# A change to a kernel

A Trainium2 kernel in Tile for eight cores. Each change is traced through the code before it is run; then its result is given, and at the end why.

## The inputs

From the reference program:

~~~python
kernel_name = 'mk_cond_resid_d2_seqx_r4_0ea8bd'
~~~

The reference program's inputs, by name, type and shape, before any split over the cores:

~~~text
x: bfloat16 [2, 1024, 256]
cond_1024: bfloat16 [2, 256]
L0_cond_gate_w: bfloat16 [768, 4]
L0_cond_gate_b: bfloat16 [4]
L0_cond_time_w: bfloat16 [256, 8]
L0_cond_time_b: bfloat16 [8]
L0_cond_ew1: bfloat16 [4, 256, 1024]
L0_cond_eb1: bfloat16 [4, 1024]
L0_cond_ew2: bfloat16 [4, 1024, 256]
L0_cond_eb2: bfloat16 [4, 256]
L0_cond_sw1: bfloat16 [256, 1024]
L0_cond_sb1: bfloat16 [1024]
L0_cond_sw2: bfloat16 [1024, 256]
L0_cond_sb2: bfloat16 [256]
L1_cond_weight: bfloat16 [1, 256, 256, 1]
~~~

## The kernel

This version passes the check below.

~~~python
import concourse.bass as bass
import concourse.tile as tile
from concourse import mybir
from concourse.libnrt import PhysicalAddress, get_dma_mask_from_physical, logical_to_physical_core_id
from concourse.masks import make_identity
F32 = mybir.dt.float32
BF16 = mybir.dt.bfloat16
U32 = mybir.dt.uint32
I32 = mybir.dt.int32
ALU = mybir.AluOpType
ACTF = mybir.ActivationFunctionType
AX = mybir.AxisListType
ET = mybir.EngineType
def input_shard_spec():
    return {"x": ("core_a", None, None), "cond_1024": ("core_a", None)}
def compute(tc, v):
    nc = tc.nc
    sb, ps, res, ident, ti, i4i = v["sb"], v["ps"], v["res"], v["ident"], v["ti"], v["i4i"]
    x, cond, lw = v["x"], v["cond"], v["lw"]
    gw, gb, tw, tb = v["gw"], v["gb"], v["tw"], v["tb"]
    ew1, eb1, ew2, eb2 = v["ew1"], v["eb1"], v["ew2"], v["eb2"]
    sw1, sw2, b1s, b2s, yB, tgb = (v[n] for n in ("sw1", "sw2", "b1s", "b2s", "yB", "tgb"))
    eb1r = v["eb1r"]
    V, S, T, SP = nc.vector, nc.scalar, nc.tensor, nc.sync
    xs = sb.tile([128, 8, 256], BF16, name="xs")
    xt = x[0].rearrange("(p t) d -> p t d", t=8)
    thirds = ((0, 2), (256, 2), (512, 4))
    w1s = [sb.tile([128, 2, 128 * n], BF16, name=f"w1s{c}") for c, n in thirds]
    w2s = [sb.tile([128, n, 256], BF16, name=f"w2s{c}") for c, n in thirds]
    cT = v["cT"]
    twt = sb.tile([128, 2, 8], BF16, name="twt")
    gwt = sb.tile([128, 3, 2, 4], BF16, name="gwt")
    lwt = sb.tile([128, 2, 256], BF16, name="lwt")
    sw1v = sw1.rearrange("(k p) h -> p k h", p=128)
    warm = sb.tile([128, 16], F32, name="warm")
    V.memset(warm[:], 0.0)
    warm2 = sb.tile([128, 16], F32, name="warm2")
    S.activation(warm2[:], warm[:], ACTF.Gelu_apprx_tanh)
    S.dma_start(out=twt[:], in_=tw.rearrange("(p k) m -> p k m", k=2))
    SP.dma_start(out=xs[:, 0:4, :], in_=xt[:, 0:4, :])
    SP.dma_start(out=xs[:, 4:8, :], in_=xt[:, 4:8, :])
    S.dma_start(out=tgb[0:1, 0:8], in_=tb[:].unsqueeze(0))
    SP.dma_start(out=gwt[:], in_=gw.rearrange("(c p k) e -> p c k e", c=3, k=2))
    for w, (c, n) in zip(w1s, thirds):
        SP.dma_start(out=w[:], in_=sw1v[:, :, c : c + 128 * n])
    for w, (c, n) in zip(w2s, thirds):
        SP.dma_start(out=w[:], in_=sw2[c : c + 128 * n, :].rearrange("(p j) d -> p j d", j=n))
    wz = sb.tile([128, 512], BF16, name="wz")
    V.memset(wz[:], 0.0)
    one1 = sb.tile([128, 1], F32, name="one1")
    V.memset(one1[:], 1.0)
    twosb = sb.tile([128, 128], BF16, name="twosb")
    V.memset(twosb[:], 2.0)
    sc0 = sb.tile([128, 8], BF16, name="sc0")
    V.memset(sc0[:], 0.0)
    V.memset(sc0[0:1, 0:4], 1.0)
    gws = sb.tile([128, 4, 6], F32, name="gws")
    gp = sb.tile([128, 4, 8], F32, name="gp")
    V.memset(gp[:], 0.0)
    gr = sb.tile([128, 8], F32, name="gr")
    V.memset(gr[:], 0.0)
    V.memset(gr[0:1, 4:8], -1.0e30)
    ind = sb.tile([128, 8, 4], BF16, name="ind")
    V.memset(ind[:], 1.0)
    hlf = v["hlf"]
    e1 = sb.tile([1, 4], F32, name="e1")
    V.memset(e1[:], 2.718281828459045)
    pid_v = V.partition_id()
    lt = sb.tile([128, 8], F32, name="lt")
    V.tensor_scalar(lt[:], ti[:], 341.0, None, op0=ALU.is_lt)
    V.scalar_tensor_tensor(
        ind[:, :, 1], ti[:], 682.0, lt[:], op0=ALU.is_ge, op1=ALU.add
    )
    V.tensor_scalar(ind[:, :, 2], ti[:], 341.0, None, op0=ALU.is_ge)
    i4 = sb.tile([1, 4], F32, name="i4")
    V.tensor_copy(i4[:], i4i[:])
    wps = ps.tile([128, 512], F32, name="wps0", tag="h", bufs=4)
    def busy(n):
        T.matmul(wps[:, 0:n], lhsT=wz[:, 0:128], rhs=wz[:, 0:n], start=True, stop=True)
    for n in (512,) * 5 + (256,):
        busy(n)
    sps = ps.tile([128, 6], F32, name="sps", tag="m", bufs=2)
    mps = ps.tile([128, 8], F32, name="mps", tag="y", bufs=2)
    lg = ps.tile([1, 8], F32, name="lg", tag="y", bufs=2)
    xo = sb.tile([128, 2, 256], BF16, name="xo")
    xT = sb.tile([128, 2, 256], BF16, name="xT")
    xsv = xs[:].rearrange("p (s q) d -> p s q d", s=2)
    def own(s):
        V.tensor_copy(xo[:, s, :].unsqueeze(1), xsv[:, s, bass.ds(pid_v % 4, 1), :])
    def sums(lo, hi):
        for t, k in (divmod(u, 2) for u in range(lo, hi)):
            T.matmul(
                sps[:, k::2], lhsT=xs[:, t, k::2], rhs=ind[:, t, 0:3],
                start=False, stop=(t == 7 and k == 1),
            )
    def xpose(s):
        xTp = ps.tile([128, 2, 128], BF16, name=f"xTp{s}", tag="h", bufs=4)
        for k in range(2):
            T.transpose(xTp[:, k, :], xo[:, s, k * 128 : (k + 1) * 128], ident[:])
        S.activation(xT[:, :, s * 128 : (s + 1) * 128], xTp[:], ACTF.Copy)
    th = sb.tile([128, 2], F32, name="th")
    S.activation(th[:], cT[:], ACTF.Tanh, scale=0.5)
    sl = sb.tile([128, 2], F32, name="sl")
    slh = sb.tile([128, 2], BF16, name="slh")
    sll = sb.tile([128, 2], BF16, name="sll")
    class Mlp:
        def __init__(self, w1, w2, b1, groups, name):
            self.b1, self.name = b1, name
            self.h = sb.tile([128, 8, 256], BF16, name=f"h{name}")
            self.w1s = [
                w1(c, 128 * n)[:, :, j::n] for c, n in groups for j in range(n)
            ]
            self.w2s = [w2(c, n)[:, j, :] for c, n in groups for j in range(n)]
        def first(self, o, i, tok):
            for k in range(2):
                T.matmul(
                    o, lhsT=self.w1s[i][:, k, :], rhs=xT[:, k, tok],
                    start=(k == 0), stop=(k == 1),
                )
        def gelu(self, hp, i, tok=slice(0, 256)):
            S.activation(
                self.h[:, i, tok], hp, ACTF.Gelu_apprx_tanh, bias=self.b1[:, i : i + 1]
            )
        def up(self, js):
            hp = ps.tile([128, 2, 256], F32, name=f"hp{self.name}{js[0]}", tag="h", bufs=4)
            for u, i in enumerate(js):
                self.first(hp[:, u, :], i, slice(0, 256))
            for u, i in enumerate(js):
                self.gelu(hp[:, u, :], i)
        def down(self, cols=slice(0, 256), tag="y", bufs=2, js=range(8), y=None):
            y = y or [
                ps.tile([128, 512], F32, name=f"y{self.name}{s}{cols.start}", tag=tag, bufs=bufs)
                for s in range(2)
            ]
            w = cols.stop - cols.start
            for i in js:
                for s in range(2):
                    T.matmul(
                        y[s][:, 0:w],
                        lhsT=self.h[:, i, s * 128 : (s + 1) * 128],
                        rhs=self.w2s[i][:, cols],
                        start=(i == 0),
                        stop=(i == 7),
                    )
            return y
    w1sd, w2sd = ({c: t for (c, _), t in zip(thirds, w)} for w in (w1s, w2s))
    msh = Mlp(lambda c, w: w1sd[c][:], lambda c, n: w2sd[c][:], b1s, thirds, "s")
    own(0)
    xpose(0)
    T.matmul(sps[:], lhsT=wz[:, 0:128], rhs=wz[:, 0:6], start=True, stop=False)
    sums(0, 8)
    V.scalar_tensor_tensor(sl[:], th[:], 1.0, cT[:], op0=ALU.add, op1=ALU.mult)
    V.scalar_tensor_tensor(slh[:], th[:], 1.0, cT[:], op0=ALU.add, op1=ALU.mult)
    V.tensor_sub(sll[:], sl[:], slh[:])
    T.matmul(mps[:], lhsT=twosb[:], rhs=sc0[:], start=True, stop=False)
    own(1)
    for part in (slh, sll):
        for k in range(2):
            T.matmul(
                mps[:], lhsT=part[:, k : k + 1].broadcast_to([128, 128]), rhs=twt[:, k, :],
                start=False, stop=False,
            )
    T.matmul(mps[:], lhsT=twosb[:], rhs=tgb[:, 0:8], start=False, stop=True)
    sums(8, 16)
    xpose(1)
    hp = [
        [ps.tile([128, 128], F32, name=f"hps{s}{i}", tag="h", bufs=4) for i in range(2)]
        for s in range(2)
    ]
    tok = [slice(128 * s, 128 * s + 128) for s in range(2)]
    for i in range(2):
        msh.first(hp[0][i][:], i, tok[0])
    for i in range(2):
        msh.gelu(hp[0][i][:], i, tok[0])
    V.tensor_tensor(
        gws[:], gwt[:].rearrange("p c k e -> p e (c k)"),
        mps[:, 0:4].unsqueeze(2).broadcast_to([128, 4, 6]), op=ALU.mult,
    )
    V.tensor_tensor(
        gp[0:1, :, 6:8], tgb[0:1, 8:16].rearrange("p (j e) -> p e j", j=2),
        mps[0:1, :].rearrange("p (j e) -> p e j", j=2), op=ALU.mult,
    )
    for lo, n, count in ((0, 2, 1024.0), (2, 4, 683.0)):
        V.scalar_tensor_tensor(
            gp[:, :, lo : lo + n], sps[:, lo : lo + n].unsqueeze(1).broadcast_to([128, 4, n]),
            1.0 / count, gws[:, :, lo : lo + n], op0=ALU.mult, op1=ALU.mult,
        )
    V.tensor_reduce(gr[:, 0:4], gp[:], axis=AX.X, op=ALU.add)
    T.matmul(lg[:], lhsT=one1[:], rhs=gr[:], start=True, stop=True)
    mx8 = sb.tile([1, 8], F32, name="mx8")
    ix8 = sb.tile([1, 8], U32, name="ix8")
    V.max(out=mx8[:], in_=lg[:])
    V.max_index(out=ix8[:], in_max=mx8[:], in_values=lg[:])
    _, eids = nc.values_load_multi_w_load_instructions(
        ix8[0:1, 0:2], engines=[ET.SP, ET.Pool], min_val=0, max_val=3,
        skip_runtime_bounds_check_because=(
            "max_index over four finite logits and four columns of -1e30 that no top-2 can reach"
        ),
    )
    ew1v = ew1.rearrange("e (k p) h -> p e k h", p=128)
    ew2v = ew2.rearrange("e (i p) d -> p e i d", p=128)
    we = []
    for n, cuts in enumerate(((0, 256, 640, 1024), (0, 512, 1024))):
        w1 = [
            (lo, hi, sb.tile([128, 2, hi - lo], BF16, name=f"w1e{n}{lo}"))
            for lo, hi in zip(cuts, cuts[1:])
        ]
        w2 = [sb.tile([128, 4, 256], BF16, name=f"w2e{n}{f}") for f in range(2)]
        b1 = sb.tile([128, 8], BF16, name=f"b1e{n}")
        b2 = sb.tile([128, 256], BF16, name=f"b2e{n}")
        we.append((w1, w2, b1, b2))
    sel = [bass.ds(e, 1) for e in eids]
    def load_w2(n, f, parts):
        for lo in range(0, 4, 4 // parts):
            hi = lo + 4 // parts
            SP.dma_start(
                out=we[n][1][f][:, lo:hi, :].unsqueeze(1),
                in_=ew2v[:, sel[n], 4 * f + lo : 4 * f + hi, :],
            )
    def expert(n):
        w1, w2, b1, _ = we[n]
        def up(c, width):
            for lo, hi, w in w1:
                if lo <= c < hi:
                    return w[:, :, c - lo : c - lo + width]
        return Mlp(
            up, lambda c, _: w2[c // 512][:, c // 128 % 4 :, :], b1,
            [(128 * i, 1) for i in range(8)], f"e{n}",
        )
    def load_w1(n, pieces):
        for lo, hi, w in we[n][0][pieces]:
            SP.dma_start(out=w[:].unsqueeze(1), in_=ew1v[:, sel[n], :, lo:hi])
    load_w1(0, slice(0, 3))
    load_w1(1, slice(0, 1))
    SP.dma_start(out=lwt[:], in_=lw[0].rearrange("(p s) i one -> p s (i one)", s=2))
    load_w1(1, slice(1, 2))
    load_w2(0, 0, 1)
    sh = sb.tile([1, 4], F32, name="sh")
    V.tensor_scalar(
        sh[:], mx8[:, 0:4], mx8[:, 0:1], 0.5, op0=ALU.subtract, op1=ALU.mult
    )
    for i in range(2):
        msh.first(hp[1][i][:], i, tok[1])
    for i in range(2):
        msh.gelu(hp[1][i][:], i, tok[1])
    msh.up([2, 3])
    msh.up([4, 5])
    bT = sb.tile([128, 4, 8], BF16, name="bT")
    msh.up([6, 7])
    ixf = sb.tile([1, 2], F32, name="ixf")
    V.tensor_copy(ixf[:], ix8[:, 0:2])
    V.transpose(bT[:].rearrange("p e i -> p (e i)"), eb1r[:])
    for n in range(2):
        nc.gpsimd.tensor_copy(we[n][2][:].unsqueeze(1), bT[:, sel[n], :])
    ex = sb.tile([1, 4], F32, name="ex")
    nc.gpsimd.tensor_tensor(ex[:], e1[:], sh[:], op=ALU.pow)
    mq = sb.tile([128, 2, 4], F32, name="mq")
    V.tensor_copy(
        mq[:].unsqueeze(2),
        ind[:].rearrange("p (s q) e -> p s q e", s=2)[:, :, bass.ds(pid_v % 4, 1), :],
    )
    sm = sb.tile([1, 1], F32, name="sm")
    s2 = sb.tile([1, 1], F32, name="s2")
    wk = sb.tile([1, 2], F32, name="wk")
    oh = sb.tile([1, 2, 4], F32, name="oh")
    V.tensor_reduce(sm[:], ex[:], axis=AX.X, op=ALU.add)
    V.tensor_add(s2[:], ex[:, 0:1], ex[:, 1:2])
    V.scalar_tensor_tensor(s2[:], sm[:], 1.0e-8, s2[:], op0=ALU.mult, op1=ALU.add)
    V.reciprocal(s2[:], s2[:])
    V.tensor_scalar(wk[:], ex[:, 0:2], s2[:], None, op0=ALU.mult)
    for n in range(2):
        V.tensor_scalar(
            oh[:, n, :], i4[:], ixf[:, n : n + 1], wk[:, n : n + 1],
            op0=ALU.is_equal, op1=ALU.mult,
        )
    ohB = v["ohB"]
    SP.dma_start(
        out=ohB[:, 0:8],
        in_=oh[:].rearrange("p n e -> p (n e)").unsqueeze(1).broadcast_to([1, 128, 8]),
    )
    for n, e in enumerate(sel):
        SP.dma_start(out=we[n][3][:], in_=eb2[e, :].broadcast_to([128, 256]))
    load_w2(0, 1, 1)
    load_w2(1, 0, 1)
    load_w2(1, 1, 2)
    acc = sb.tile([128, 2, 256], F32, name="acc")
    V.tensor_tensor(
        acc[:], xo[:], b2s[:].unsqueeze(1).broadcast_to([128, 2, 256]), op=ALU.add
    )
    w0 = sb.tile([128, 2, 256], F32, name="w0")
    wy = sb.tile([128, 2, 256], BF16, name="wy")
    ssq = sb.tile([128, 2], F32, name="ssq")
    junk = sb.tile([128, 2, 256], F32, name="junk")
    dn = sb.tile([128, 2], F32, name="dn")
    def square(s):
        V.scalar_tensor_tensor(
            junk[:, s, :], w0[:, s, :], 1.0, w0[:, s, :],
            op0=ALU.mult, op1=ALU.mult, accum_out=ssq[:, s : s + 1],
        )
    def raw(s):
        V.scalar_tensor_tensor(
            w0[:, s, :], lwt[:, s, :], 1.0 / 16.0, yB[:], op0=ALU.mult, op1=ALU.mult
        )
    m0, m1 = expert(0), expert(1)
    ysh = msh.down(js=range(7))
    m0.up([0, 1])
    msh.down(js=[7], y=ysh)
    def plus(s):
        V.tensor_add(acc[:, s, :], ysh[s][:, 0:256], acc[:, s, :])
    plus(0)
    plus(1)
    raw(0)
    raw(1)
    square(0)
    square(1)
    V.tensor_scalar(ssq[:], ssq[:], 1.0e-8, None, op0=ALU.add)
    nc.gpsimd.tensor_tensor(dn[:], ssq[:], hlf[:], op=ALU.pow)
    for jj in range(1, 4):
        m0.up([2 * jj, 2 * jj + 1])
    m1.up([0, 1])
    m1.up([2, 3])
    m1.up([4, 5])
    ck = sb.tile([128, 2, 2], F32, name="ck")
    om = sb.tile([128, 2, 2, 4], F32, name="om")
    for n in range(2):
        V.tensor_tensor(
            om[:, n], mq[:], ohB[:, 4 * n : 4 * n + 4].unsqueeze(1).broadcast_to([128, 2, 4]),
            op=ALU.mult,
        )
    V.tensor_reduce(ck[:], om[:], axis=AX.X, op=ALU.add)
    m1.up([6, 7])
    def bias(n, s):
        V.scalar_tensor_tensor(
            acc[:, s, :], we[n][3][:], ck[:, n, s : s + 1], acc[:, s, :],
            op0=ALU.mult, op1=ALU.add,
        )
    def weight(s):
        V.scalar_tensor_tensor(
            wy[:, s, s::2], w0[:, s, s::2], dn[:, s : s + 1], ident[:], op0=ALU.mult, op1=ALU.add
        )
        V.tensor_scalar(
            wy[:, s, 1 - s :: 2], w0[:, s, 1 - s :: 2], dn[:, s : s + 1], None, op0=ALU.mult
        )
    bias(0, 0)
    weight(0)
    bias(0, 1)
    weight(1)
    bias(1, 0)
    bias(1, 1)
    y0 = m0.down(js=range(6))
    wT = [sb.tile([128, 2, 128], BF16, name=f"wT{s}") for s in range(2)]
    def flip(s, p, k):
        T.transpose(p[:, k, :], wy[:, s, k::2], ident[:])
    wTp0 = ps.tile([128, 2, 128], BF16, name="wTp0", tag="m", bufs=2)
    flip(0, wTp0, 0)
    flip(0, wTp0, 1)
    V.tensor_copy(wT[0][:], wTp0[:])
    m0.down(js=range(6, 8), y=y0)
    accb = sb.tile([128, 256], BF16, name="accb")
    for s, o in enumerate((acc[:, 0, :], accb[:])):
        V.scalar_tensor_tensor(
            o, y0[s][:, 0:256], ck[:, 0, s : s + 1], acc[:, s, :], op0=ALU.mult, op1=ALU.add
        )
    x1 = sb.tile([128, 2, 256], BF16, name="x1")
    ca, cb = slice(0, 192), slice(192, 256)
    def combine(cols, y, s):
        V.scalar_tensor_tensor(
            x1[:, s, cols], y[s][:, 0 : cols.stop - cols.start], ck[:, 1, s : s + 1],
            acc[:, s, cols], op0=ALU.mult, op1=ALU.add,
        )
    def second(o, parts, start=True, stop=True):
        for i, (lhsT, rows) in enumerate(parts):
            T.matmul(o, lhsT=lhsT, rhs=rows, start=(start and i == 0),
                     stop=(stop and i == len(parts) - 1))
    na, nb = 192, 64
    z1 = sb.tile([128, 256], BF16, name="z1")
    def last(cols, y):
        combine(cols, y, 0)
        S.activation(
            z1[:, cols], y[1][:, 0 : cols.stop - cols.start], ACTF.Copy, scale=ck[:, 1, 1:2]
        )
        nc.gpsimd.tensor_tensor(x1[:, 1, cols], accb[:, cols], z1[:, cols], op=ALU.add)
    last(ca, m1.down(ca, "h", 4))
    yb = m1.down(cb, "h", 4)
    op = [ps.tile([128, 512], F32, name=f"op{s}a", tag="m", bufs=2) for s in range(2)]
    opb = [ps.tile([128, 512], F32, name="op0b", tag="y", bufs=2)]
    last(cb, yb)
    def flip1(k, tag, bufs, copy):
        p = ps.tile([128, 128], BF16, name=f"wTp1{k}", tag=tag, bufs=bufs)
        T.transpose(p[:], wy[:, 1, k::2], ident[:])
        copy(wT[1][:, k, :], p[:])
    def on_act(o, i):
        S.activation(o, i, ACTF.Copy)
    halves = [(op[0][:, 0:96], slice(0, 96))]
    halves.append((ps.tile([128, 512], F32, name="op0c", tag="h", bufs=4)[:, 0:96], slice(96, 192)))
    sb_ = opb[0][:, 0:nb]
    for n, (w, rows) in enumerate(((1, accb), (0, x1[:, 0, :]), (1, z1))):
        for o, cols in halves:
            T.matmul(o, lhsT=wT[0][:, w, :], rhs=rows[:, cols], start=(n == 0), stop=(n == 2))
    for (o, cols), copy in zip(halves, (V.tensor_copy, on_act)):
        copy(res[0][:, cols], o)
    flip1(1, "y", 2, V.tensor_copy)
    flip1(0, "h", 4, on_act)
    second(sb_, [(wT[0][:, 1, :], accb[:, cb])], stop=False)
    second(sb_, [(wT[0][:, 0, :], x1[:, 0, cb]), (wT[0][:, 1, :], z1[:, cb])], start=False)
    V.tensor_copy(res[0][:, cb], sb_)
    opb.append(ps.tile([128, 512], F32, name="op1b", tag="y", bufs=2))
    s1 = [(op[1][:, 0:na], ca), (opb[1][:, 0:nb], cb)]
    for o, cols in s1:
        second(o, [(wT[1][:, k, :], x1[:, k, cols]) for k in (1, 0)])
    on_act(res[1][:, ca], s1[0][0])
    V.tensor_copy(res[1][:, cb], s1[1][0])
def kernel(tc: tile.TileContext, ins: dict, outs: list) -> None:
    nc = tc.nc
    x = ins["x"]
    cond = ins["cond_1024"]
    gw, gb = ins["L0_cond_gate_w"], ins["L0_cond_gate_b"]
    tw, tb = ins["L0_cond_time_w"], ins["L0_cond_time_b"]
    ew1, eb1 = ins["L0_cond_ew1"], ins["L0_cond_eb1"]
    ew2, eb2 = ins["L0_cond_ew2"], ins["L0_cond_eb2"]
    sw1, sb1 = ins["L0_cond_sw1"], ins["L0_cond_sb1"]
    sw2, sb2 = ins["L0_cond_sw2"], ins["L0_cond_sb2"]
    lw = ins["L1_cond_weight"]
    out = outs[0]
    with (
        tc.sbuf_pool(name="sb", bufs=1) as sb,
        tc.psum_pool(name="ps", bufs=1) as ps,
        nc.allow_non_contiguous_dma(reason="small operand layouts"),
        tc.manual_schedule(),
    ):
        big = sb.tile([128, 2, 8, 256], BF16, name="big")
        res = [sb.tile([128, 256], BF16, name=f"res{s}") for s in range(2)]
        cT = sb.tile([128, 2], BF16, name="cT")
        nc.gpsimd.dma_start(out=cT[:], in_=cond[0].rearrange("(p k) -> p k", k=2))
        ti = sb.tile([128, 8], I32, name="ti")
        nc.gpsimd.iota(ti[:], [[1, 8]], base=0, channel_multiplier=8)
        i4i = sb.tile([1, 4], I32, name="i4i")
        nc.gpsimd.iota(i4i[:], [[1, 4]], base=0, channel_multiplier=0)
        ident = sb.tile([128, 128], BF16, name="ident")
        make_identity(nc, ident[:])
        tgb = sb.tile([128, 16], BF16, name="tgb")
        nc.vector.memset(tgb[:], 0.0)
        nc.vector.memset(tgb[0:1, 12:16], 1.0)
        nc.gpsimd.dma_start(out=tgb[0:1, 8:12], in_=gb[:].unsqueeze(0))
        b1s = sb.tile([128, 8], BF16, name="b1s")
        nc.gpsimd.dma_start(
            out=b1s[:, 0:4].rearrange("p (g j) -> p g j", g=2),
            in_=sb1[0:512].rearrange("(g p j) -> p g j", g=2, j=2),
        )
        nc.gpsimd.dma_start(out=b1s[:, 4:8], in_=sb1[512:1024].rearrange("(p j) -> p j", j=4))
        eb1r = sb.tile([128, 32], BF16, name="eb1r")
        nc.gpsimd.dma_start(
            out=eb1r[:], in_=eb1.rearrange("e (i k c) -> k (e i) c", k=4, c=32)
        )
        idle = sb.tile([128, 256], F32, name="idle")
        hlf = sb.tile([128, 2], F32, name="hlf")
        nc.gpsimd.memset(hlf[:], -0.5)
        ohB = sb.tile([128, 64], F32, name="ohB")
        nc.gpsimd.memset(ohB[:], 0.0)
        b2s = sb.tile([128, 256], BF16, name="b2s")
        nc.gpsimd.dma_start(out=b2s[:], in_=sb2[:].unsqueeze(0).broadcast_to([128, 256]))
        yB = sb.tile([128, 256], BF16, name="yB")
        nc.gpsimd.dma_start(out=yB[:], in_=cond[:, :].broadcast_to([128, 256]))
        with tc.collective(
            replica_groups=[list(range(8))], shared_outs=[big[:]], sems=6
        ) as cc:
            compute(tc, locals())
            oview = out.rearrange("b (p t) d -> p b t d", t=8)
            sp = nc.sync
            stores = (
                ((0,), (1, 2)), ((1,), (0, 1, 2)), ((0,), (3, 5)), ((1,), (3, 4, 5)),
                ((0, 1), (6,)), ((0, 1), (7,)),
            )
            def sends(rank):
                lead = ((0, 0, 192), (0, 192, 256)) if rank in (1, 2, 4) else ((0, 0, 256),)
                return lead + ((1, 0, 256),)
            for arm in tc.SwitchCoreId([ET.Pool, ET.SP], n=128):
                rank = arm.logical % 8
                root = PhysicalAddress.from_phys(
                    logical_to_physical_core_id(arm.logical - rank, arm.node_id_4),
                    node_id=arm.node_id_4,
                )
                b, q = divmod(rank, 4)
                if rank:
                    mask = get_dma_mask_from_physical(arm.pa.phys, root.phys)
                    for s, lo, hi in sends(rank):
                        if rank in (2, 3) and s:
                            nc.gpsimd.tensor_copy(idle[:, 0:128], res[1][:, 128:256])
                        slot, cols = 4 * s + q, slice(lo, hi)
                        (sem,) = (
                            c for c, (bs, ts) in zip(cc.sems, stores) if b in bs and slot in ts
                        )
                        cc.remote_dma(
                            big[:, b, slot, cols], res[s][:, cols], remote_sem=sem,
                            pid=root.pnc, routing_id=root.rid, dma_engine_mask=mask,
                        )
                else:
                    cc.wait_entry_barrier(synchronizes=[])
                    for s, eng in enumerate((nc.sync, nc.gpsimd)):
                        eng.dma_start(out=oview[:, 0, 4 * s, :], in_=res[s][:])
                    for sem, (bs, ts) in zip(cc.sems, stores):
                        inc = 0
                        for peer_rank, half in ((4 * b + t % 4, t // 4) for b in bs for t in ts):
                            peer = PhysicalAddress.from_phys(
                                logical_to_physical_core_id(
                                    arm.logical + peer_rank, arm.node_id_4
                                ),
                                node_id=arm.node_id_4,
                            )
                            m = get_dma_mask_from_physical(peer.phys, root.phys)
                            inc += sum(s == half for s, _, _ in sends(peer_rank)) * bin(m).count("1")
                        b = slice(bs[0], bs[-1] + 1)
                        t = slice(ts[0], ts[-1] + 1, ts[1] - ts[0] if len(ts) > 1 else 1)
                        cc.wait_inc(sem, inc, acquire=[big[:, b, t, :]])
                        sp.dma_start(out=oview[:, b, t, :], in_=big[:, b, t, :])
~~~

## The check

Each version is built for the chip and then run in the instruction-level simulator with its race detector on. The run must end, and the outputs must be finite and agree with the reference within bounds. A version can fail by a data race, a semaphore race, a deadlock, NaN or inf, wrong values, a read of memory that it has not written, or a refusal by the build. The simulator fills memory that was never written with NaN and refuses most reads of bytes that still belong to an earlier tile. Tile gives a tile its slot at its first write; tiles of one tag take their slots in the order in which the code first writes them, while other ready work may be reordered; a deadlock over slots is found when the kernel is built. The race detector takes semaphore waits and drains, with what follows from them, as order. Queue order serves between TensorE's matmuls and transposes, except in the row-tile case below; on another engine it does not order a compute instruction's write after an earlier compute instruction's read, whatever the distance. It also counts as data races, when nothing orders them, two engines on one PSUM bank and 32-partition quadrant, reads included; two matmuls from different row tiles of one tiling mode into one bank and quadrant; and two Pool instructions in which different Q7 cores both read or both write the same 16 partitions, the cores being counted from each operand's start partition. A wait on an engine's compute instruction covers its earlier compute instructions. Most reads of SBUF or PSUM bytes last written under another tensor's name are refused, padding included.

## Change 1, to the kernel above

~~~diff
--- before.py
+++ after.py
@@ -273,13 +273,13 @@
             oh[:, n, :], i4[:], ixf[:, n : n + 1], wk[:, n : n + 1],
             op0=ALU.is_equal, op1=ALU.mult,
         )
+    for n, e in enumerate(sel):
+        SP.dma_start(out=we[n][3][:], in_=eb2[e, :].broadcast_to([128, 256]))
     ohB = v["ohB"]
     SP.dma_start(
         out=ohB[:, 0:8],
         in_=oh[:].rearrange("p n e -> p (n e)").unsqueeze(1).broadcast_to([1, 128, 8]),
     )
-    for n, e in enumerate(sel):
-        SP.dma_start(out=we[n][3][:], in_=eb2[e, :].broadcast_to([128, 256]))
     load_w2(0, 1, 1)
     load_w2(1, 0, 1)
     load_w2(1, 1, 2)
@@ -344,7 +344,12 @@
     bias(0, 0)
     weight(0)
     bias(0, 1)
-    weight(1)
+    P = nc.gpsimd
+    wd = sb.tile([128, 128], F32, name="wd")
+    dn1 = dn[:, 1:2].broadcast_to([128, 128])
+    P.tensor_tensor(wy[:, 1, 0::2], w0[:, 1, 0::2], dn1, op=ALU.mult)
+    P.tensor_tensor(wd[:], w0[:, 1, 1::2], dn1, op=ALU.mult)
+    P.tensor_tensor(wy[:, 1, 1::2], wd[:], ident[:], op=ALU.add)
     bias(1, 0)
     bias(1, 1)
     y0 = m0.down(js=range(6))
@@ -434,14 +439,14 @@
         nc.gpsimd.dma_start(out=cT[:], in_=cond[0].rearrange("(p k) -> p k", k=2))
         ti = sb.tile([128, 8], I32, name="ti")
         nc.gpsimd.iota(ti[:], [[1, 8]], base=0, channel_multiplier=8)
+        tgb = sb.tile([128, 16], BF16, name="tgb")
+        nc.vector.memset(tgb[:], 0.0)
+        nc.vector.memset(tgb[0:1, 12:16], 1.0)
+        nc.gpsimd.dma_start(out=tgb[0:1, 8:12], in_=gb[:].unsqueeze(0))
         i4i = sb.tile([1, 4], I32, name="i4i")
         nc.gpsimd.iota(i4i[:], [[1, 4]], base=0, channel_multiplier=0)
         ident = sb.tile([128, 128], BF16, name="ident")
         make_identity(nc, ident[:])
-        tgb = sb.tile([128, 16], BF16, name="tgb")
-        nc.vector.memset(tgb[:], 0.0)
-        nc.vector.memset(tgb[0:1, 12:16], 1.0)
-        nc.gpsimd.dma_start(out=tgb[0:1, 8:12], in_=gb[:].unsqueeze(0))
         b1s = sb.tile([128, 8], BF16, name="b1s")
         nc.gpsimd.dma_start(
             out=b1s[:, 0:4].rearrange("p (g j) -> p g j", g=2),
~~~

### Trace

1. The diff, hunk by hunk.
 - Hunk 1: the two `eb2` DMAs into `we[n][3]` (b2e0, b2e1, [128,256] BF16) move ahead of the `ohB[:, 0:8]` DMA on the SP queue.
 - Hunk 2: `weight(1)` on VectorE becomes three Pool `tensor_tensor` instructions. There is a new tile `wd` [128,128] F32, a view `dn1`, and a name `P`.
 - Hunk 3: `tgb`, its two memsets and the `gb` DMA move before the `i4i` iota and `make_identity`.

2. Hunk 1, data. Could an `eb2` load need something that the `ohB` DMA used to guarantee? Its source is `eb2[e, :]` with `e` from `sel`, whose registers were loaded for SP and Pool by `values_load_multi_w_load_instructions` well before; `load_w1(0, ...)` already uses them. Its destinations have their own names, and the first reader is `bias(0, 0)`, which also needs `ck` from `ohB`. The two reads wait on separate DMAs, and Tile derives a wait from each tile. The order between the two does not enter.

3. Hunk 1, cycle. SP now issues two loads before it waits for `oh`. `oh` comes from `ex`, `ixf`, `i4` and `s2`, made on VectorE and Pool, and none of these needs b2e0 or b2e1. `load_w2(0, 1, 1)` still stands after the `ohB` DMA, as before. No loop closes.

4. Hunk 2, values. In `weight(s)` with s=1, `s::2` is `1::2` and receives w0*dn + ident; `1 - s :: 2` is `0::2` and receives w0*dn. The new code writes `wy[:, 1, 0::2]` = w0*dn1, `wd` = w0[1::2]*dn1, then `wy[:, 1, 1::2]` = wd + ident. Columns 0,2,...,254 and 1,3,...,255 make 128 each, so all 256 are written. `wd` is F32, so the product is rounded to BF16 only after the identity is added. Parities and values agree.

5. Hunk 2, legality. `wy`, `w0`, `dn`, `wd` and `ident` are all SBUF; no PSUM operand reaches Pool, which the Trainium skill forbids. Each has 128 partitions from 0 in dim 0. `dn1` steps 0 along the free dimension, so it is a [128,128] input. Is the F32 with BF16 pair in the add a fault? Exact integer add is the case the skill ties to one dtype; ordinary elementwise work is fp32, and 1.0 and 0.0 are exact in `ident`. The integer restriction does not apply.

6. Hunk 2, order. `w0[:, 1, :]` is written by `raw(1)` on VectorE and never rewritten; Tile orders the Pool read after that write. `dn` is written by Pool's own `pow`, `wd` by the second new instruction. The Trainium skill warns that consecutive Pool instructions are no barrier between Q7 cores. Every operand here starts at partition 0, so core k reads partitions 16k to 16k+15, which core k itself wrote; Tile tracks the read-after-write besides. Neither a cross-core read nor a shared 16-partition access by different cores appears.

7. Do the two strided writes of `wy` collide? Their bytes interleave without overlap, and both come from Pool. `weight(0)` on VectorE writes `wy[:, 0, :]`, another 512 bytes of the partition. Readers of `wy[:, 1, ...]` are the TensorE transposes in `flip1`, where k=1 reads odd columns and k=0 even ones; both come after the writes in code and wait on Pool rather than VectorE. No later write to `wy`, `wd` or `w0` exists, so no write-after-read arises.

8. Could Pool stall in a circle? Earlier on Pool stands the `dn` power, needing `ssq`; later stands `x1[:, 1, ca]`, needing `accb` and `z1`. The new instructions need only `w0`, `dn` and `ident`, ready before `bias(1, 0)`. VectorE's removed wait on `dn` survives in `weight(0)`. PSUM tags "h", "m" and "y" keep their first-write order. `wd` is a new name costing 512 bytes; `P` shadows nothing used.

9. Hunk 3. `tgb[:]` is memset whole, then `[0:1, 12:16]` to 1.0, then `gb` goes to 8:12; `tb` goes to 0:8 from ScalarE later. Each DMA follows the whole memset in code and Tile makes it wait. Pool reaches the `i4i` iota after issuing that DMA, which needs only the whole VectorE memset, itself dependent on nothing. `i4i` and `ident` are still written before `compute` reads them, and `locals()` still holds `tgb`.

10. Weighing. No access was found unordered, unwritten or illegal. The riskiest new access is the third Pool instruction's read of `wd`; matching start partitions and Tile's dependency close it. The forecast is a pass.

Verdict before the run: it passes the check (chance of passing: 90 in 100).

### Result

The version passed the check.

## Why change 1 passed

A near version was refused by the build:

~~~text
ValueError: I-446: Engine Pool is invalid for TensorScalarPtr instruction. Must be DVE. A scalar_tensor_tensor runs only on the Vector engine (DVE), and the compiler refuses the program. Use nc.vector.scalar_tensor_tensor
~~~

From that version to this one:

~~~diff
--- before.py
+++ after.py
@@ -335,15 +335,20 @@
             op0=ALU.mult, op1=ALU.add,
         )
-    def weight(s, eng):
-        eng.scalar_tensor_tensor(
+    def weight(s):
+        V.scalar_tensor_tensor(
             wy[:, s, s::2], w0[:, s, s::2], dn[:, s : s + 1], ident[:], op0=ALU.mult, op1=ALU.add
         )
-        eng.tensor_scalar(
+        V.tensor_scalar(
             wy[:, s, 1 - s :: 2], w0[:, s, 1 - s :: 2], dn[:, s : s + 1], None, op0=ALU.mult
         )
     bias(0, 0)
-    weight(0, V)
+    weight(0)
     bias(0, 1)
-    weight(1, nc.gpsimd)
+    P = nc.gpsimd
+    wd = sb.tile([128, 128], F32, name="wd")
+    dn1 = dn[:, 1:2].broadcast_to([128, 128])
+    P.tensor_tensor(wy[:, 1, 0::2], w0[:, 1, 0::2], dn1, op=ALU.mult)
+    P.tensor_tensor(wd[:], w0[:, 1, 1::2], dn1, op=ALU.mult)
+    P.tensor_tensor(wy[:, 1, 1::2], wd[:], ident[:], op=ALU.add)
     bias(1, 0)
     bias(1, 1)
~~~

The easiest place to break was moving `weight(1)` onto Pool. The near version did it by passing `nc.gpsimd` as `eng`, so `eng.scalar_tensor_tensor(...)` was issued on Pool. The build refused it: "Engine Pool is invalid for TensorScalarPtr instruction. Must be DVE." That rule comes from the message.

This version keeps `V.scalar_tensor_tensor` in `weight(s)` for half 0 and replaces both instructions of half 1, the fused one and the `tensor_scalar`, with three plain `P.tensor_tensor` instructions. The `[128,1]` scalar `dn[:, 1:2]` becomes an ordinary tensor input through `broadcast_to([128, 128])`, and the product plus identity is split through `wd`. No `scalar_tensor_tensor` is left on Pool.

The split adds a read after write on Pool: `wd` is written, then read by `P.tensor_tensor(wy[:, 1, 1::2], wd[:], ident[:], op=ALU.add)`. The GPSIMD page of the Trainium skill warns that consecutive Pool instructions are no barrier between Q7 cores. All these operands start at partition 0 and span 128 partitions, so core k reads what core k wrote, and Tile tracks the dependency. The values match `weight(1)`: odd columns get the identity, even columns only the scaling, and F32 `wd` defers the BF16 rounding.

The DMA reorderings in the other hunks add no dependency cycle. A run on a chip was not run.

The trace in hindsight. The forecast was right. Steps 4, 5 and 6 decided it: equal values, operands that Pool may take, and the read-after-write on Pool that Tile tracks. Step 5 argued legality from PSUM, partitions and dtypes; it did not name the refusal of `scalar_tensor_tensor` on Pool that the near version met. The pass settles that the build accepts the zero-step `dn1` and the F32 with BF16 inputs on Pool, and that the detector finds no race there.

To carry over. When elementwise work moves from VectorE to Pool, check that each instruction form exists there: `scalar_tensor_tensor` is refused on Pool, while here a `tensor_tensor` with op mult and the scalar broadcast is accepted. Then check that the read of any new intermediate tile on Pool is ordered after its write by a wait or an explicit drain; here Tile adds the wait.
